# A change to a kernel

A Trainium2 kernel in raw Bass. Each change is traced through the code before it is run; then its result is given, and at the end why.

## The inputs

From the reference program:

~~~python
kernel_name = 'mk_adaln_ffn_d1_seqx_r8_fed4b7'
~~~

The reference program's inputs, by name, type and shape:

~~~text
x: float32 [32, 32, 512]
itok_B_2_6: int32 [32]
L0_cond_W_gate: float32 [1376, 512]
L0_cond_W_up: float32 [1376, 512]
L0_cond_W_down: float32 [512, 1376]
L0_cond_A_gate: float32 [1, 16, 16, 512]
L0_cond_B_gate: float32 [1, 16, 1376, 16]
L0_cond_A_up: float32 [1, 16, 16, 512]
L0_cond_B_up: float32 [1, 16, 1376, 16]
L0_cond_A_down: float32 [1, 16, 16, 1376]
L0_cond_B_down: float32 [1, 16, 512, 16]
L0_ffn_router_weight: float32 [64, 512]
L0_ffn_router_bias: float32 [64]
L0_ffn_expert_bias: float32 [64, 512]
~~~

## The kernel

This version passes the check below. Parts that the changes do not touch are left out, as marked.

~~~python
from contextlib import ExitStack
import concourse.bass as bass
from concourse import mybir
F32 = mybir.dt.float32
F32R = mybir.dt.float32r
I32 = mybir.dt.int32
ALU = mybir.AluOpType
ACT = mybir.ActivationFunctionType
AX_X = mybir.AxisListType.X
P = 128
SEQ = 32
RANK = 16
ADAPTERS = 16
H = 512
F = 1376
E = 64
BATCH = 32
TOKENS = BATCH * SEQ
HC = H // P
FC = -(-F // P)
ROWS = P // RANK
GT = ROWS * SEQ
BT = 512
BLOCKS = TOKENS // BT
assert BLOCKS == 2
GB = BT // GT
BB = BT // SEQ
GROUPS = BLOCKS * GB
TC = BT // P
MATS = 2
GU = MATS * P
A_GU = MATS * HC * RANK
# ... lines 33 to 41 stand in the diff
        self.blk = blk
        self.known = first if pair is None else None
        self.j = first + run
        self.n = blk * FC + first + run
        self.slot = (blk * FC + first) % 2
        self.fills = (blk * FC + first) // 2 + 1 + (0 if pair is None else pair)
        self.first, self.pair = first, pair
    def shift(self, by):
        if self.known is not None and self.known + by >= FC:
            return Step(self.blk + 1, self.known + by - FC)
# ... lines 52 to 58 stand in the diff
        body(Step(blk, head, pair))
        body(Step(blk, head + 1, pair))
    for j in range(FC - tail, FC):
        body(Step(blk, j))
T_ORDER = [(0, 0), (0, 1)]
for _b in range(BLOCKS):
    T_ORDER += [(_b + 1, 0), (_b, 2), (_b + 1, 1)] if _b + 1 < BLOCKS else [(_b, 2)]
def t_count(blk, m):
    return T_ORDER.index((blk, m)) + 1
def build(nc, x_t, adapter, adapter_rows, lane, masks, w_in, a_tab, b_tab, b_down_tab, router_t, router_bias,
          expert_bias, out_t):
    ctx = ExitStack()
    with ctx:
        def sb(name, shape, dt=F32):
            return ctx.enter_context(nc.sbuf_tensor(name, shape, dt))
        def bank(name):
            return ctx.enter_context(nc.psum_tensor(name, [P, 512], F32))
        def sem(name):
            return ctx.enter_context(nc.semaphore(name))
        x_raw = sb("x_raw", [P, HC, BT])
        w_raw = [sb(f"w_raw{s}", [P, HC * GU + H]) for s in range(2)]
        b_raw = [sb(f"b_raw{s}", [P, GB, GU]) for s in range(2)]
        bd_raw = sb("bd_raw", [P, GB, H])
        a_raw = sb("a_raw", [P, BATCH, A_ROW])
        x_s = [[sb(f"x_{k}{b}", [P, HC, BT], F32R) for k in ("hi", "lo")] for b in range(BLOCKS)]
        w_s = [[sb(f"w_{k}{s}", [P, HC * GU + H], F32R) for k in ("hi", "lo")] for s in range(2)]
        b_s = [[sb(f"b_{k}{s}", [P, GB, GU], F32R) for k in ("hi", "lo")] for s in range(2)]
        ad_s = [[sb(f"ad_{k}{s}", [P, BB * RANK], F32R) for k in ("hi", "lo")] for s in range(2)]
        bd_s = [sb(f"bd_{k}", [P, GB, H], F32R) for k in ("hi", "lo")]
        agu_s = [sb(f"agu_{k}", [P, MATS * HC, BB * RANK], F32R) for k in ("hi", "lo")]
        t_s = [[sb(f"t{m}_{k}", [P, BT], F32R) for k in ("hi", "lo")] for m in range(3)]
        act_s = [[sb(f"act_{k}{s}", [P, BT], F32R) for k in ("hi", "lo")] for s in range(2)]
        t_f = sb("t_f", [P, BT])
        silu = sb("silu", [P, BT])
        act_f = sb("act_f", [P, BT])
        down = sb("down", [P, HC, BT])
# ... lines 95 to 114 stand in the diff
        idx_base = sb("idx_base", [P, GROUPS], I32)
        two_chunks = sb("two_chunks", [P, GB], I32)
        idx = [sb(f"idx{s}", [P, GB], I32) for s in range(2)]
        gate_ps = bank("gate_ps")
        up_ps = bank("up_ps")
# ... lines 120 to 127 stand in the diff
        a_loaded = [sem(f"a_loaded{b}") for b in range(BLOCKS)]
        adapter_loaded = sem("adapter_loaded")
        rows_loaded = sem("rows_loaded")
        mask_loaded = sem("mask_loaded")
        small_loaded = sem("small_loaded")
# ... lines 133 to 136 left out
        ones_ready = sem("ones_ready")
        x_hi = sem("x_hi")
        x_lo = sem("x_lo")
        agu_hi = sem("agu_hi")
        agu_lo = sem("agu_lo")
        gu_hi = sem("gu_hi")
        gu_lo = sem("gu_lo")
# ... lines 144 to 146 left out
        bd_lo = sem("bd_lo")
        t_masked = sem("t_masked")
        t_hi = sem("t_hi")
        t_lo = sem("t_lo")
        t_done = sem("t_done")
# ... lines 152 to 157 stand in the diff
        act_lo = sem("act_lo")
        block_done = sem("block_done")
        down_v = sem("down_v")
        down_a = sem("down_a")
        logits_done = sem("logits_done")
        router_step = sem("router_step")
# ... lines 164 to 170 stand in the diff
        scaled_p = sem("scaled_p")
        added_v = sem("added_v")
        added_p = sem("added_p")
        mix_done = sem("mix_done")
        mixed = sem("mixed")
        stored = sem("stored")
        def raw(tile):
            return tile.bitcast(F32)
        block = ctx.enter_context(nc.Block())
# ... lines 180 to 230 stand in the diff
            pool.wait_ge(step_ready, 1)
            pool.wait_ge(idx_ready, 2)
            def gather_b(st):
                if st.reuses():
                    pool.wait_ge(gu_lo, st.n - 1)
                at = idx[st.slot]
                if st.known is not None and st.known < 2:
                    nc.gpsimd.tensor_scalar(at[:, :], idx_base[:, st.blk * GB:(st.blk + 1) * GB], st.known * ADAPTERS * RANK,
                                            None, ALU.add).then_inc(idx_step, 1)
                else:
                    nc.gpsimd.tensor_tensor(at[:, :], at[:, :], two_chunks[:, :], ALU.add).then_inc(idx_step, 1)
                pool.wait_ge(idx_step, st.n + 1)
                pool.sem_inc(idx_taken, 1)
# ... lines 244 to 289 stand in the diff
                act_copy(w_s[s][0][:, 0:HC * GU], w_raw[s][:, 0:HC * GU])
                act.wait_ge(b_loaded[s], 16 * GB * st.fills)
# ... lines 292 to 297 stand in the diff
                act_copy(ad_s[s][0][:, :].rearrange("p (b r) -> p b r", r=RANK), a_down_of(st.blk, st.j)).then_inc(d_hi, 1)
            def t_head(blk, m):
                act.wait_ge(t_masked, t_count(blk, m))
                act_copy(t_s[m][0][:, :], t_f[:, :]).then_inc(t_hi, 1)
# ... lines 302 to 370 stand in the diff
                dve.wait_ge(d_hi, st.n + 1)
                sub(w_s[s][1][:, HC * GU:], w_raw[s][:, HC * GU:], w_s[s][0][:, HC * GU:])
                view = [t[:, :].rearrange("p (b r) -> p b r", r=RANK) for t in ad_s[s]]
                sub(view[1], a_down_of(st.blk, st.j), view[0]).then_inc(d_lo, 1)
            def t_split(src, blk, m):
                if t_count(blk, m) > 1:
                    dve.wait_ge(t_lo, t_count(blk, m) - 1)
                for g in range(GB):
                    cols = slice(g * GT, (g + 1) * GT)
                    last = nc.vector.tensor_tensor(t_f[:, cols], src[:, cols], block_diag, ALU.mult)
# ... lines 381 to 431 stand in the diff
            dve.wait_ge(t_done, 1)
# ... lines 433 to 480 stand in the diff
                pe.matmul(out, w[0], x[0], start=start, stop=False, skip_group_check=True)
                pe.matmul(out, w[0], x[1], start=False, stop=False, skip_group_check=True)
                return pe.matmul(out, w[1], x[0], start=False, stop=stop, skip_group_check=True)
            def both(pair, *at):
                return [t[at] for t in pair]
# ... lines 486 to 496 stand in the diff
                        last = three(aux_ps[:, g * GT:(g + 1) * GT],
                                     both(agu_s, ALLP, m * HC + c, slice(g * P, (g + 1) * P)),
# ... lines 499 to 524 stand in the diff
                pe.wait_ge(act_lo, st.n + 1)
                first = st.known == 0
# ... lines 527 to 539 stand in the diff
                pe.wait_ge(t_lo, t_count(blk, 2))
                for h in range(HC):
                    for g in range(GB):
# ... lines 543 to 588 stand in the diff
                down_step(Step(blk, FC - 1))
# ... lines 590 to 600 stand in the diff
    from concourse import mybir as mb
    from concourse.bass_utils import run_bass_kernel_spmd
    pre = "L0_cond_"
    get = {k: np.ascontiguousarray(v) for k, v in inputs.items()}
    pad = FC * P
# ... lines 606 to 609 left out
    x_t = get["x"].reshape(TOKENS, H).T.reshape(HC, P, TOKENS).transpose(1, 0, 2)
# ... lines 611 to 613 left out
    w_in = np.concatenate([gu, wd], axis=2)
# ... lines 615 to 618 left out
    a_tab = np.concatenate([a_gu, a_down], axis=2)
    b_gu = np.stack([hidden_major(get[pre + k][0].transpose(0, 2, 1), pad).reshape(ADAPTERS * RANK, FC, P)
                     for k in ("B_gate", "B_up")], axis=2)
    b_tab = b_gu.transpose(1, 0, 2, 3).reshape(FC * ADAPTERS * RANK, GU)
    b_down = get[pre + "B_down"][0].transpose(0, 2, 1).reshape(ADAPTERS * RANK, H)
    adapter = get["itok_B_2_6"].reshape(1, BATCH)
    adapter_rows = np.repeat(adapter[0], RANK).reshape(GROUPS, P).T
    lane = (np.arange(P) % RANK).astype(np.int32).reshape(P, 1)
# ... lines 627 to 633 stand in the diff
    arrays = {k: np.ascontiguousarray(v) for k, v in arrays.items()}
    nc = bacc.Bacc("TRN2", target_bir_lowering=False, num_devices=1)
    args = {k: nc.dram_tensor(k, v.shape, mb.dt.from_np(v.dtype), kind="ExternalInput").ap() for k, v in arrays.items()}
    out = nc.dram_tensor("out_t", (P, HC, TOKENS), mb.dt.float32, kind="ExternalOutput").ap()
    build(nc, out_t=out, **args)
    got = run_bass_kernel_spmd(nc, [arrays], core_ids=[0]).results[0]["out_t"]
    return got.transpose(2, 1, 0).reshape(BATCH, SEQ, H)
~~~

## The check

Each version is built for the chip and then run in the instruction-level simulator with its race detector on. The run must end, and the outputs must be finite and agree with the reference within bounds. A version can fail by a data race, a semaphore race, a deadlock, NaN or inf, wrong values, a read of memory that it has not written, or a refusal by the build. The simulator fills memory that was never written with NaN and refuses most reads of bytes that still belong to an earlier tile.

## Change 1, to the kernel above

~~~diff
--- before.py
+++ after.py
@@ -33,9 +33,11 @@
 A_ROW = A_GU + FC * RANK
 ALL = BLOCKS * FC
 LORA_SCALE = 0.5
-HEAD = 3
-TAIL = 2
-RS = 7
+HEAD = (3, 5)
+TAIL = (0, 2)
+RS = 6
+A_POOL = 6
+LOWEST = -3.4028235e38
 class Step:
     def __init__(self, blk, first, pair=None):
         run = 0 if pair is None else 2 * pair
@@ -52,7 +54,8 @@
         return Step(self.blk, self.first + by, self.pair)
     def reuses(self):
         return self.known is None or self.n >= 2
-def steps(eng, blk, body, head=HEAD, tail=TAIL):
+def steps(eng, blk, body, tail=None):
+    head, tail = HEAD[blk], TAIL[blk] if tail is None else tail
     for j in range(head):
         body(Step(blk, j))
     with eng.Fori(0, (FC - head - tail) // 2, 1) as pair:
@@ -95,20 +98,21 @@
         logits = sb("logits", [P, TC, E])
         probs = sb("probs", [P, TC, E])
         rest = sb("rest", [P, TC, E])
-        weights = sb("weights", [P, TC, E])
-        row_max = sb("row_max", [P, TC])
         row_sum = sb("row_sum", [P, TC])
         row_inv = sb("row_inv", [P, TC])
         top8 = sb("top8", [P, TC, 8])
-        w_t = sb("w_t", [E, BT])
+        w_t = sb("w_t", [2 * E, BT], F32R)
         wsum = sb("wsum", [P, BT])
+        ebias = down[:, 0, :]
         mask = sb("mask", [P, GT + P])
         block_diag = mask[:, 0:GT]
         ident = mask[:, GT:GT + P]
-        ones = sb("ones", [E, P])
+        ident_r = sb("ident_r", [P, P], F32R)
+        ones = sb("ones", [2 * E, P], F32R)
         wr = sb("wr", [P, HC, E])
-        rbias = sb("rbias", [P, E])
-        ebias = sb("ebias", [E, H])
+        rbias = sb("rbias", [1, E])
+        ebias_hi = sb("ebias_hi", [2 * E, H], F32R)
+        ebias_lo = sb("ebias_lo", [E, H], F32R)
         lane_sb = sb("lane_sb", [P, 1], I32)
         rows_sb = sb("rows_sb", [P, GROUPS], I32)
         adapter_sb = sb("adapter_sb", [1, BATCH], I32)
@@ -120,8 +124,16 @@
         down_ps = [bank(f"down_ps{h}") for h in range(HC)]
         td_ps = bank("td_ps")
         aux_ps = bank("aux_ps")
+        x_first = sem("x_first")
+        gu_early = [sem(f"gu_early{s}") for s in range(2)]
+        early_hi = sem("early_hi")
+        early_lo = sem("early_lo")
+        a_loaded_p = sem("a_loaded_p")
+        ident_ready = sem("ident_ready")
+        ebias_hi_done = sem("ebias_hi_done")
+        ebias_lo_done = sem("ebias_lo_done")
         x_loaded = [sem(f"x_loaded{b}") for b in range(BLOCKS)]
-        x_again = [sem(f"x_again{b}") for b in range(BLOCKS)]
+        x_again = sem("x_again")
         w_loaded = [sem(f"w_loaded{s}") for s in range(2)]
         b_loaded = [sem(f"b_loaded{s}") for s in range(2)]
         bd_loaded = sem("bd_loaded")
@@ -152,6 +164,7 @@
         gate_done = sem("gate_done")
         up_done = sem("up_done")
         down_done = sem("down_done")
+        td_done = sem("td_done")
         silu_done = sem("silu_done")
         mul_done = sem("mul_done")
         act_hi = sem("act_hi")
@@ -164,7 +177,8 @@
         exp_done = sem("exp_done")
         weights_done = sem("weights_done")
         wt_done = sem("wt_done")
-        wt_copied = sem("wt_copied")
+        wt_hi = sem("wt_hi")
+        wt_lo = sem("wt_lo")
         wsum_done = sem("wsum_done")
         wsum_copied = sem("wsum_copied")
         scaled_v = sem("scaled_v")
@@ -180,51 +194,52 @@
         @block.sync
         def _(sp):
             sp.dma_start(adapter_sb[:, :], adapter).then_inc(adapter_loaded, 16)
-            sp.dma_start(rows_sb[:, :], adapter_rows).then_inc(rows_loaded, 16)
-            sp.dma_start(lane_sb[:, :], lane).then_inc(rows_loaded, 16)
-            sp.dma_start(x_raw[:, :, :], x_t[:, :, 0:BT]).then_inc(x_loaded[0], 16)
+            sp.dma_start(x_raw[:, 0:1, :], x_t[:, 0:1, 0:BT]).then_inc(x_first, 16)
+            def w_row(j):
+                return w_in[bass.ds(j, 1), :, :].rearrange("a p n -> (a p) n")
             def load_w(st):
                 if st.reuses():
                     sp.wait_ge(d_lo, st.n - 1)
-                sp.dma_start(w_raw[st.slot][:, :], w_in[bass.ds(st.j, 1), :, :].rearrange("a p n -> (a p) n")).then_inc(w_loaded[st.slot], 16)
-            def load_a(blk, b):
-                which = sp.value_load(adapter_sb[0:1, bass.ds(b, 1)], min_val=0, max_val=ADAPTERS - 1)
-                sp.dma_start(a_raw[:, bass.ds(b, 1), :].rearrange("p b n -> p (b n)"),
-                             a_tab[bass.ds(which, 1), :, :].rearrange("a p n -> (a p) n")).then_inc(a_loaded[blk], 16)
-            load_w(Step(0, 0))
-            load_w(Step(0, 1))
+                sp.dma_start(w_raw[st.slot][:, :], w_row(st.j)).then_inc(w_loaded[st.slot], 16)
+            def load_a(start, count, loaded):
+                which = [sp.value_load(adapter_sb[0:1, bass.ds(start + k, 1)], min_val=0, max_val=ADAPTERS - 1)
+                         for k in range(count)]
+                for k in range(count):
+                    sp.dma_start(a_raw[:, bass.ds(start + k, 1), :].rearrange("p b n -> p (b n)"),
+                                 a_tab[bass.ds(which[k], 1), :, :].rearrange("a p n -> (a p) n")).then_inc(loaded, 16)
+            sp.dma_start(w_raw[0][:, 0:HC * GU], w_in[0, :, 0:HC * GU]).then_inc(gu_early[0], 16)
+            sp.dma_start(rows_sb[:, :], adapter_rows).then_inc(rows_loaded, 16)
+            sp.dma_start(lane_sb[:, :], lane).then_inc(rows_loaded, 16)
+            sp.dma_start(x_raw[:, 1:, :], x_t[:, 1:, 0:BT]).then_inc(x_loaded[0], 16)
+            sp.dma_start(w_raw[1][:, 0:HC * GU], w_in[1, :, 0:HC * GU]).then_inc(gu_early[1], 16)
+            sp.wait_ge(adapter_loaded, 16)
+            with sp.Fori(0, 2, 1) as part:
+                load_a((BB - A_POOL) // 2 * part, (BB - A_POOL) // 2, a_loaded[0])
             sp.dma_start(mask[:, :], masks).then_inc(mask_loaded, 16)
-            sp.wait_ge(adapter_loaded, 16)
-            with sp.Fori(0, BB, 1) as b:
-                load_a(0, b)
-            for dst, src in ((wr[:, :, :], router_t), (rbias[:, :], router_bias), (ebias[:, :], expert_bias)):
+            for s in range(2):
+                sp.dma_start(w_raw[s][:, HC * GU:], w_in[s, :, HC * GU:]).then_inc(w_loaded[s], 16)
+            load_w(Step(0, 2))
+            for dst, src in ((wr[:, :, :], router_t), (rbias[:, :], router_bias), (ebias[0:E, :], expert_bias),
+                             (ebias[E:2 * E, :], expert_bias)):
                 sp.dma_start(dst, src).then_inc(small_loaded, 16)
-            sp.wait_ge(x_lo, 1)
+            sp.wait_ge(early_lo, HC)
             sp.dma_start(x_raw[:, :, :], x_t[:, :, BT:2 * BT]).then_inc(x_loaded[1], 16)
-            load_w(Step(0, 2))
-            with sp.Fori(BB, BATCH, 1) as b:
-                load_a(1, b)
             with sp.Fori(0, (FC - 3) // 2, 1) as pair:
                 load_w(Step(0, 3, pair))
                 load_w(Step(0, 4, pair))
+                load_a(BB + 4 * pair, 4, a_loaded[1])
             load_w(Step(1, 0))
-            sp.wait_ge(x_lo, 2)
-            sp.dma_start(x_raw[:, :, :], x_t[:, :, 0:BT]).then_inc(x_again[0], 16)
+            sp.wait_ge(x_lo, 1)
+            sp.dma_start(x_raw[:, :, :], x_t[:, :, 0:BT]).then_inc(x_again, 16)
             with sp.Fori(0, (FC - 1) // 2, 1) as pair:
                 load_w(Step(1, 1, pair))
                 load_w(Step(1, 2, pair))
             for blk in range(BLOCKS):
+                result = down if blk == BLOCKS - 1 else x_raw
                 for h in range(HC):
                     sp.wait_ge(mixed, blk * HC + h + 1)
-                    sp.dma_start(out_t[:, h:h + 1, blk * BT:(blk + 1) * BT], x_raw[:, h:h + 1, :]).then_inc(stored, 16)
-                if blk == 0:
-                    sp.wait_ge(stored, HC * 16)
-                    sp.dma_start(x_raw[:, :, :], x_t[:, :, BT:2 * BT]).then_inc(x_again[1], 16)
+                    sp.dma_start(out_t[:, h:h + 1, blk * BT:(blk + 1) * BT], result[:, h:h + 1, :]).then_inc(stored, 16)
             sp.wait_ge(stored, BLOCKS * HC * 16)
-        def residual(tt, blk, h, sem_scaled, sem_added, wait, count):
-            tt(down[:, h, :], down[:, h, :], wsum[:, :], ALU.mult).then_inc(sem_scaled, 1)
-            wait(sem_scaled, count)
-            tt(x_raw[:, h, :], x_raw[:, h, :], down[:, h, :], ALU.add).then_inc(sem_added, 1)
         @block.gpsimd
         def _(pool):
             nc.gpsimd.memset(two_chunks[:, :], 2 * ADAPTERS * RANK).then_inc(step_ready, 1)
@@ -244,46 +259,72 @@
                 for g in range(GB):
                     pool.indirect_dma_start(b_raw[st.slot][:, g, :], None, b_tab[:, :],
                                             bass.IndirectOffsetOnAxis(ap=at[:, g:g + 1], axis=0)).then_inc(b_loaded[st.slot], 16)
-            def sum_residual(blk):
-                pool.wait_ge(wsum_copied, blk + 1)
-                pool.wait_ge(down_a, 2 * blk + 2)
-                pool.wait_ge(x_again[blk], 16)
-                for h in (2, 3):
-                    residual(nc.gpsimd.tensor_tensor, blk, h, scaled_p, added_p, pool.wait_ge, 2 * blk + h - 1)
+            def load_a(start, count):
+                which = [pool.value_load(adapter_sb[0:1, bass.ds(start + k, 1)], min_val=0, max_val=ADAPTERS - 1)
+                         for k in range(count)]
+                for k in range(count):
+                    pool.dma_start(a_raw[:, bass.ds(start + k, 1), :].rearrange("p b n -> p (b n)"),
+                                   a_tab[bass.ds(which[k], 1), :, :].rearrange("a p n -> (a p) n")).then_inc(a_loaded_p, 16)
+            def scale_rows(blk, h):
+                nc.gpsimd.tensor_tensor(down[:, h, :], down[:, h, :], wsum[:, :], ALU.mult).then_inc(scaled_p, 1)
+            def body(st):
+                if st.known == 1 and st.blk == 0:
+                    pool.wait_ge(adapter_loaded, 16)
+                    with pool.Fori(0, 2, 1) as part:
+                        load_a(BB - A_POOL + A_POOL // 2 * part, A_POOL // 2)
+                gather_b(st)
+                if st.known == 1:
+                    if st.blk:
+                        pool.wait_ge(bd_lo, st.blk)
+                    for g in range(GB):
+                        col = st.blk * GB + g
+                        pool.indirect_dma_start(bd_raw[:, g, :], None, b_down_tab[:, :],
+                                                bass.IndirectOffsetOnAxis(ap=idx_base[:, col:col + 1], axis=0)).then_inc(bd_loaded, 16)
+                if st.blk and st.known == 4:
+                    pool.wait_ge(wsum_copied, st.blk)
+                    pool.wait_ge(down_a, 2 * st.blk)
+                    pool.wait_ge(down_v, 2 * st.blk)
+                    pool.wait_ge(x_again, 16)
+                    for h in range(HC):
+                        scale_rows(st.blk - 1, h)
+                        pool.wait_ge(scaled_p, h + 1)
+                        nc.gpsimd.tensor_tensor(x_raw[:, h, :], x_raw[:, h, :], down[:, h, :], ALU.add).then_inc(added_p, 1)
             for blk in range(BLOCKS):
-                def body(st):
-                    gather_b(st)
-                    if st.known == 1:
-                        if st.blk:
-                            pool.wait_ge(bd_lo, st.blk)
-                        for g in range(GB):
-                            col = st.blk * GB + g
-                            pool.indirect_dma_start(bd_raw[:, g, :], None, b_down_tab[:, :],
-                                                    bass.IndirectOffsetOnAxis(ap=idx_base[:, col:col + 1], axis=0)).then_inc(bd_loaded, 16)
-                    if st.blk and st.known == 4:
-                        sum_residual(st.blk - 1)
-                steps(pool, blk, body, head=5)
-            sum_residual(BLOCKS - 1)
+                steps(pool, blk, body, tail=0)
+            pool.wait_ge(wsum_copied, BLOCKS)
+            pool.wait_ge(down_a, 2 * BLOCKS)
+            pool.wait_ge(down_v, 2 * BLOCKS)
+            for h in (2, 3):
+                scale_rows(BLOCKS - 1, h)
         def act_copy(dst, src):
             return nc.scalar.activation(dst, src, ACT.Copy)
         def a_down_of(blk, j):
             return a_raw[:, blk * BB:(blk + 1) * BB, bass.ds(A_GU + j * RANK, RANK)]
-        def a_gu_of(blk, k):
-            return a_raw[:, blk * BB:(blk + 1) * BB, k * RANK:(k + 1) * RANK]
+        def a_gu_of(blk, m):
+            at = a_raw[:, blk * BB:(blk + 1) * BB, m * HC * RANK:(m + 1) * HC * RANK]
+            return at.rearrange("p b (c r) -> p c b r", r=RANK)
+        def agu_at(k, m):
+            return agu_s[k][:, m * HC:(m + 1) * HC, :].rearrange("p c (b r) -> p c b r", r=RANK)
+        def gate_bank(st):
+            return down_ps[2] if st.known == 1 and st.blk == 0 else gate_ps
+        def up_bank(st):
+            return down_ps[3] if st.known == 1 and st.blk == 0 else up_ps
         @block.scalar
         def _(act):
-            def split_x(blk):
-                act.wait_ge(x_loaded[blk], 16)
-                act_copy(x_s[blk][0][:, :, :], x_raw[:, :, :]).then_inc(x_hi, 1)
             def split_agu(blk):
-                act.wait_ge(a_loaded[blk], 16 * BB)
+                act.wait_ge(a_loaded[blk], 16 * (BB if blk else BB - A_POOL))
                 if blk:
                     act.wait_ge(t_done, 2 * blk)
-                for k in range(MATS * HC):
-                    last = act_copy(agu_s[0][:, k, :].rearrange("p (b r) -> p b r", r=RANK), a_gu_of(blk, k))
-                last.then_inc(agu_hi, 1)
+                if not blk:
+                    act.wait_ge(a_loaded_p, 16 * A_POOL)
+                for m in range(MATS):
+                    act_copy(agu_at(0, m), a_gu_of(blk, m)).then_inc(agu_hi, 1)
             def split_gu(st):
                 s, n = st.slot, st.n
+                if not st.reuses():
+                    act.wait_ge(b_loaded[s], 16 * GB)
+                    act_copy(b_s[s][0][:, :, :], b_raw[s][:, :, :]).then_inc(gu_hi, 1)
+                    return
                 act.wait_ge(w_loaded[s], 16 * st.fills)
                 if st.reuses():
                     act.wait_ge(up_done, n - 1)
@@ -292,6 +333,7 @@
                 act_copy(b_s[s][0][:, :, :], b_raw[s][:, :, :]).then_inc(gu_hi, 1)
             def split_d(st):
                 s, n = st.slot, st.n
+                act.wait_ge(w_loaded[s], 16 * st.fills)
                 if st.reuses():
                     act.wait_ge(down_done, n - 1)
                 act_copy(w_s[s][0][:, HC * GU:], w_raw[s][:, HC * GU:])
@@ -302,69 +344,80 @@
             def router_exp(blk):
                 act.wait_ge(router_step, RS * blk + 3)
                 nc.scalar.activation(probs[:, :, :], logits[:, :, :], ACT.Exp).then_inc(exp_done, 1)
-            def copy_wt(blk):
+            def head_wt(blk):
                 act.wait_ge(wt_done, blk + 1)
-                act_copy(w_t[:, :], aux_ps[0:E, :]).then_inc(wt_copied, 1)
+                act_copy(w_t[0:E, :], aux_ps[0:E, :]).then_inc(wt_hi, 1)
             def copy_wsum(blk):
                 act.wait_ge(wsum_done, blk + 1)
-                act_copy(wsum[:, :], aux_ps[:, :]).then_inc(wsum_copied, 1)
-            split_x(0)
+                act_copy(wsum[:, :], (aux_ps if blk < BLOCKS - 1 else td_ps)[:, :]).then_inc(wsum_copied, 1)
+            act.wait_ge(x_first, 16)
+            for c in range(HC):
+                if c == 1:
+                    act.wait_ge(x_loaded[0], 16)
+                act_copy(x_s[0][0][:, c, :], x_raw[:, c, :])
+                if c == 0:
+                    act.wait_ge(gu_early[0], 16)
+                act_copy(w_s[0][0][:, c * GU:(c + 1) * GU], w_raw[0][:, c * GU:(c + 1) * GU]).then_inc(early_hi, 1)
+            act.wait_ge(gu_early[1], 16)
+            act_copy(w_s[1][0][:, 0:HC * GU], w_raw[1][:, 0:HC * GU]).then_inc(early_hi, 1)
             split_gu(Step(0, 0))
             split_agu(0)
             t_head(0, 0)
             t_head(0, 1)
+            split_gu(Step(0, 1))
             for blk in range(BLOCKS):
                 def body(st):
+                    if st.blk and st.known == 2:
+                        copy_wsum(st.blk - 1)
                     split_d(st)
-                    if not (st.blk == BLOCKS - 1 and st.known == FC - 1):
+                    if not (st.known == FC - 1 or st.known == 0 and not st.blk):
                         split_gu(st.shift(1))
                     act.wait_ge(gate_done, st.n + 1)
-                    nc.scalar.activation(silu[:, :], gate_ps[:, :], ACT.Silu).then_inc(silu_done, 1)
+                    nc.scalar.activation(silu[:, :], gate_bank(st)[:, :], ACT.Silu).then_inc(silu_done, 1)
                     act.wait_ge(mul_done, st.n + 1)
                     act_copy(act_s[st.slot][0][:, :], act_f[:, :]).then_inc(act_hi, 1)
-                    if st.blk == 0 and st.known == 1:
-                        split_x(1)
                     if st.blk == 0 and st.known == 2:
-                        split_agu(1)
+                        act.wait_ge(x_loaded[1], 16)
+                        act_copy(x_s[1][0][:, :, :], x_raw[:, :, :]).then_inc(x_hi, 1)
+                        act.wait_ge(small_loaded, 64)
+                        act.wait_ge(mask_loaded, 16)
+                        act_copy(ebias_hi[:, :], ebias[:, :]).then_inc(ebias_hi_done, 1)
+                        act_copy(ident_r[:, :], ident).then_inc(ident_ready, 1)
                     if st.known == 2:
                         act.wait_ge(bd_loaded, 16 * GB * (st.blk + 1))
                         if st.blk:
-                            act.wait_ge(block_done, st.blk)
+                            act.wait_ge(block_done, HC * st.blk)
                         act_copy(bd_s[0][:, :, :], bd_raw[:, :, :]).then_inc(bd_hi, 1)
                     if st.blk and st.known == 0:
                         router_exp(st.blk - 1)
                     if st.blk and st.known == 1:
-                        copy_wt(st.blk - 1)
-                        copy_wsum(st.blk - 1)
+                        head_wt(st.blk - 1)
                 steps(act, blk, body)
                 if blk + 1 < BLOCKS:
+                    split_agu(blk + 1)
                     t_head(blk + 1, 0)
                 t_head(blk, 2)
                 if blk + 1 < BLOCKS:
                     t_head(blk + 1, 1)
-                act.wait_ge(block_done, blk + 1)
-                for h in (2, 3):
+                for h in (0, 2):
+                    act.wait_ge(block_done, HC * blk + h + 1)
                     act_copy(down[:, h, :], down_ps[h][:, :]).then_inc(down_a, 1)
             router_exp(BLOCKS - 1)
-            copy_wt(BLOCKS - 1)
+            head_wt(BLOCKS - 1)
             copy_wsum(BLOCKS - 1)
         @block.vector
         def _(dve):
             def sub(dst, src, head):
                 return nc.vector.tensor_tensor(dst, src, raw(head), ALU.subtract)
-            def split_x(blk):
-                dve.wait_ge(x_hi, blk + 1)
-                sub(x_s[blk][1][:, :, :], x_raw[:, :, :], x_s[blk][0][:, :, :]).then_inc(x_lo, 1)
             def split_agu(blk):
-                dve.wait_ge(agu_hi, blk + 1)
-                for k in range(MATS * HC):
-                    view = [t[:, k, :].rearrange("p (b r) -> p b r", r=RANK) for t in agu_s]
-                    last = sub(view[1], a_gu_of(blk, k), view[0])
-                last.then_inc(agu_lo, 1)
+                for m in range(MATS):
+                    dve.wait_ge(agu_hi, MATS * blk + m + 1)
+                    sub(agu_at(1, m), a_gu_of(blk, m), agu_at(0, m)).then_inc(agu_lo, 1)
             def split_gu(st):
                 s = st.slot
                 dve.wait_ge(gu_hi, st.n + 1)
-                sub(w_s[s][1][:, 0:HC * GU], w_raw[s][:, 0:HC * GU], w_s[s][0][:, 0:HC * GU])
+                if st.reuses():
+                    sub(w_s[s][1][:, 0:HC * GU], w_raw[s][:, 0:HC * GU], w_s[s][0][:, 0:HC * GU])
                 sub(b_s[s][1][:, :, :], b_raw[s][:, :, :], b_s[s][0][:, :, :]).then_inc(gu_lo, 1)
             def split_d(st):
                 s = st.slot
@@ -381,51 +434,48 @@
                 last.then_inc(t_masked, 1)
                 dve.wait_ge(t_hi, t_count(blk, m))
                 sub(t_s[m][1][:, :], t_f[:, :], t_s[m][0][:, :]).then_inc(t_lo, 1)
-            def tokens_experts(v):
-                return v.unsqueeze(2).to_broadcast([P, TC, E])
             def router(blk):
                 base = RS * blk
+                sums = aux_ps[:, 0:TC * E].rearrange("p (c e) -> p c e", e=E)
                 dve.wait_ge(logits_done, blk + 1)
-                dve.wait_ge(small_loaded, 48)
-                nc.vector.tensor_tensor(logits[:, :, :], aux_ps[:, 0:TC * E].rearrange("p (c e) -> p c e", e=E),
-                                        rbias[:, :].unsqueeze(1).to_broadcast([P, TC, E]), ALU.add).then_inc(router_step, 1)
+                for c in range(TC):
+                    last = nc.vector.max(top8[:, c, :], sums[:, c, :])
+                last.then_inc(router_step, 1)
                 dve.wait_ge(router_step, base + 1)
-                nc.vector.tensor_reduce(row_max[:, :], logits[:, :, :], AX_X, ALU.max).then_inc(router_step, 1)
-                dve.wait_ge(router_step, base + 2)
-                nc.vector.tensor_tensor(logits[:, :, :], logits[:, :, :], tokens_experts(row_max[:, :]),
+                nc.vector.tensor_tensor(logits[:, :, :], sums, top8[:, :, 0:1].to_broadcast([P, TC, E]),
                                         ALU.subtract).then_inc(router_step, 1)
+                for c in range(TC):
+                    last = nc.vector.match_replace(rest[:, c, :], top8[:, c, :], sums[:, c, :], LOWEST)
+                last.then_inc(router_step, 1)
+                dve.wait_ge(router_step, base + 3)
+                nc.vector.tensor_tensor(rest[:, :, :], sums, rest[:, :, :], ALU.not_equal).then_inc(router_step, 1)
                 dve.wait_ge(exp_done, blk + 1)
+                nc.vector.tensor_reduce(row_sum[:, :], probs[:, :, :], AX_X, ALU.add).then_inc(router_step, 1)
+                dve.wait_ge(router_step, base + 5)
+                nc.vector.reciprocal(row_inv[:, :], row_sum[:, :]).then_inc(router_step, 1)
+                dve.wait_ge(router_step, base + RS)
                 for c in range(TC):
-                    nc.vector.max(top8[:, c, :], probs[:, c, :])
-                nc.vector.tensor_reduce(row_sum[:, :], probs[:, :, :], AX_X, ALU.add).then_inc(router_step, 1)
-                dve.wait_ge(router_step, base + 4)
-                nc.vector.reciprocal(row_inv[:, :], row_sum[:, :]).then_inc(router_step, 1)
-                for c in range(TC):
-                    last = nc.vector.match_replace(rest[:, c, :], top8[:, c, :], probs[:, c, :], 0.0)
-                last.then_inc(router_step, 1)
-                dve.wait_ge(router_step, base + 6)
-                nc.vector.tensor_tensor(rest[:, :, :], probs[:, :, :], rest[:, :, :], ALU.subtract).then_inc(router_step, 1)
-                dve.wait_ge(router_step, base + RS)
-                nc.vector.tensor_tensor(weights[:, :, :], rest[:, :, :], tokens_experts(row_inv[:, :]),
-                                        ALU.mult).then_inc(weights_done, 1)
-            def sum_residual(blk):
-                dve.wait_ge(wsum_copied, blk + 1)
-                dve.wait_ge(x_again[blk], 16)
-                for h in (0, 1):
-                    residual(nc.vector.tensor_tensor, blk, h, scaled_v, added_v, dve.wait_ge, 2 * blk + h + 1)
+                    nc.vector.scalar_tensor_tensor(probs[:, c, :], probs[:, c, :], row_inv[:, c:c + 1], rest[:, c, :],
+                                                   ALU.mult, ALU.mult).then_inc(weights_done, 1)
+            def rest_wt(blk):
+                dve.wait_ge(wt_hi, blk + 1)
+                nc.vector.tensor_tensor(w_t[E:2 * E, :], aux_ps[0:E, :], raw(w_t[0:E, :]), ALU.subtract).then_inc(wt_lo, 1)
             def mix(blk, h):
                 dve.wait_ge(mix_done, blk * HC + h + 1)
-                if h < 2:
-                    dve.wait_ge(added_v, 2 * blk + h + 1)
-                else:
-                    dve.wait_ge(added_p, 2 * blk + h - 1)
+                dve.wait_ge(added_p, h + 1)
                 nc.vector.tensor_tensor(x_raw[:, h, :], aux_ps[:, :], x_raw[:, h, :], ALU.add).then_inc(mixed, 1)
             dve.wait_ge(rows_loaded, 32)
             nc.vector.tensor_scalar(rows_sb[:, :], rows_sb[:, :], RANK, None, ALU.mult).then_inc(idx_ready, 1)
-            nc.vector.memset(ones[:, :], 1.0).then_inc(ones_ready, 1)
+            nc.vector.memset(raw(ones[:, :]), 1.0).then_inc(ones_ready, 1)
             dve.wait_ge(idx_ready, 1)
             nc.vector.tensor_tensor(idx_base[:, :], rows_sb[:, :], lane_sb[:, :].to_broadcast([P, GROUPS]), ALU.add).then_inc(idx_ready, 1)
-            split_x(0)
+            for c in range(HC):
+                dve.wait_ge(early_hi, c + 1)
+                sub(x_s[0][1][:, c, :], x_raw[:, c, :], x_s[0][0][:, c, :])
+                at = slice(c * GU, (c + 1) * GU)
+                sub(w_s[0][1][:, at], w_raw[0][:, at], w_s[0][0][:, at]).then_inc(early_lo, 1)
+            dve.wait_ge(early_hi, HC + 1)
+            sub(w_s[1][1][:, 0:HC * GU], w_raw[1][:, 0:HC * GU], w_s[1][0][:, 0:HC * GU]).then_inc(early_lo, 1)
             split_gu(Step(0, 0))
             split_agu(0)
             dve.wait_ge(mask_loaded, 16)
@@ -433,48 +483,66 @@
             t_split(aux_ps, 0, 0)
             dve.wait_ge(t_done, 2)
             t_split(aux_ps, 0, 1)
+            split_gu(Step(0, 1))
             for blk in range(BLOCKS):
                 def body(st):
+                    if st.blk and st.known == 3:
+                        mix(st.blk - 1, 2)
+                    split_d(st)
+                    if not (st.known == FC - 1 or st.known == 0 and not st.blk):
+                        split_gu(st.shift(1))
                     if st.blk and st.known == 2:
-                        sum_residual(st.blk - 1)
-                    split_d(st)
-                    if not (st.blk == BLOCKS - 1 and st.known == FC - 1):
-                        split_gu(st.shift(1))
+                        mix(st.blk - 1, 0)
+                    if st.blk and st.known == 3:
+                        mix(st.blk - 1, 3)
                     dve.wait_ge(silu_done, st.n + 1)
                     dve.wait_ge(up_done, st.n + 1)
                     if st.known is None or st.n >= 1:
                         dve.wait_ge(act_lo, st.n)
-                    nc.vector.tensor_tensor(act_f[:, :], up_ps[:, :], silu[:, :], ALU.mult).then_inc(mul_done, 1)
+                    nc.vector.tensor_tensor(act_f[:, :], up_bank(st)[:, :], silu[:, :], ALU.mult).then_inc(mul_done, 1)
                     dve.wait_ge(act_hi, st.n + 1)
                     sub(act_s[st.slot][1][:, :], act_f[:, :], act_s[st.slot][0][:, :]).then_inc(act_lo, 1)
-                    if st.blk == 0 and st.known == 1:
-                        split_x(1)
                     if st.blk == 0 and st.known == 2:
-                        split_agu(1)
+                        dve.wait_ge(x_hi, 1)
+                        sub(x_s[1][1][:, :, :], x_raw[:, :, :], x_s[1][0][:, :, :]).then_inc(x_lo, 1)
+                        dve.wait_ge(ebias_hi_done, 1)
+                        sub(ebias_lo[:, :], ebias[0:E, :], ebias_hi[0:E, :]).then_inc(ebias_lo_done, 1)
                     if st.known == 2:
                         dve.wait_ge(bd_hi, st.blk + 1)
                         sub(bd_s[1][:, :, :], bd_raw[:, :, :], bd_s[0][:, :, :]).then_inc(bd_lo, 1)
                     if st.blk and st.known == 0:
                         router(st.blk - 1)
+                    if st.blk and st.known == 1:
+                        rest_wt(st.blk - 1)
                     if st.blk and st.known == 2:
-                        for h in range(HC):
-                            mix(st.blk - 1, h)
+                        mix(st.blk - 1, 1)
                 steps(dve, blk, body)
+                if blk + 1 < BLOCKS:
+                    split_agu(blk + 1)
                 if blk + 1 < BLOCKS:
                     dve.wait_ge(t_done, 2 * blk + 3)
                     t_split(aux_ps, blk + 1, 0)
-                dve.wait_ge(down_done, FC * (blk + 1))
+                dve.wait_ge(td_done, GB * FC * (blk + 1))
                 t_split(td_ps, blk, 2)
                 if blk + 1 < BLOCKS:
                     dve.wait_ge(t_done, 2 * blk + 4)
                     t_split(aux_ps, blk + 1, 1)
-                dve.wait_ge(block_done, blk + 1)
-                for h in (0, 1):
+                for h in (1, 3):
+                    dve.wait_ge(block_done, HC * blk + h + 1)
                     nc.vector.tensor_copy(down[:, h, :], down_ps[h][:, :]).then_inc(down_v, 1)
-            router(BLOCKS - 1)
-            sum_residual(BLOCKS - 1)
+            blk = BLOCKS - 1
+            router(blk)
+            rest_wt(blk)
+            dve.wait_ge(wsum_copied, BLOCKS)
+            dve.wait_ge(down_a, 2 * BLOCKS)
             for h in range(HC):
-                mix(BLOCKS - 1, h)
+                if h < 2:
+                    nc.vector.tensor_tensor(down[:, h, :], down[:, h, :], wsum[:, :], ALU.mult).then_inc(scaled_v, 1)
+                    dve.wait_ge(scaled_v, h + 1)
+                else:
+                    dve.wait_ge(scaled_p, HC * blk + h - 1)
+                dve.wait_ge(mix_done, HC * blk + h + 1)
+                nc.vector.tensor_tensor(down[:, h, :], down_ps[h][:, :], down[:, h, :], ALU.add).then_inc(mixed, 1)
         @block.tensor
         def _(pe):
             def three(out, w, x, start=False, stop=False):
@@ -486,11 +554,12 @@
             ALLP = slice(None)
             def a_x(blk, m):
                 if m == 0:
-                    pe.wait_ge(agu_lo, blk + 1)
-                    pe.wait_ge(x_lo, blk + 1)
+                    pe.wait_ge(agu_lo, MATS * blk + 1)
                     if blk:
+                        pe.wait_ge(x_lo, blk)
                         pe.wait_ge(t_masked, t_count(blk - 1, 1))
                 else:
+                    pe.wait_ge(agu_lo, MATS * blk + 2)
                     pe.wait_ge(t_masked, t_count(blk, 0))
                 for g in range(GB):
                     for c in range(HC):
@@ -499,26 +568,49 @@
                                      both(x_s[blk], ALLP, c, slice(g * GT, (g + 1) * GT)),
                                      start=(c == 0), stop=(c == HC - 1))
                 last.then_inc(t_done, 1)
-            def project(blk, m, s, out):
-                for c in range(HC):
-                    at = c * GU + m * P
-                    three(out[:, :], both(w_s[s], ALLP, slice(at, at + P)), both(x_s[blk], ALLP, c, ALLP), start=(c == 0))
+            def w_x(blk, m, s, out, c):
+                at = c * GU + m * P
+                three(out[:, :], both(w_s[s], ALLP, slice(at, at + P)), both(x_s[blk], ALLP, c, ALLP), start=(c == 0))
+            def b_a_x(m, s, out):
                 for g in range(GB):
                     cols = slice(g * GT, (g + 1) * GT)
                     last = three(out[:, cols], both(b_s[s], ALLP, g, slice(m * P, (m + 1) * P)), both(t_s[m], ALLP, cols),
                                  stop=(g == GB - 1))
                 return last
-            def gate_up(st):
+            def project(blk, m, s, out):
+                for c in range(HC):
+                    w_x(blk, m, s, out, c)
+                return b_a_x(m, s, out)
+            def gate(st):
                 pe.wait_ge(gu_lo, st.n + 1)
                 if st.known == 0:
                     pe.wait_ge(t_lo, t_count(st.blk, 1))
-                later = st.known is None or st.n >= 1
-                if later:
-                    pe.wait_ge(silu_done, st.n)
+                pe.wait_ge(silu_done, st.n)
                 project(st.blk, 0, st.slot, gate_ps).then_inc(gate_done, 1)
-                if later:
-                    pe.wait_ge(mul_done, st.n)
+            def up(st):
+                pe.wait_ge(mul_done, st.n)
                 project(st.blk, 1, st.slot, up_ps).then_inc(up_done, 1)
+            def first_steps():
+                for j in range(2):
+                    st = Step(0, j)
+                    for c in range(HC):
+                        if c == 0 or j == 0:
+                            pe.wait_ge(early_lo, (c if j == 0 else HC) + 1)
+                        w_x(0, 0, st.slot, gate_bank(st), c)
+                        w_x(0, 1, st.slot, up_bank(st), c)
+                a_x(0, 0)
+                a_x(0, 1)
+                for j in range(2):
+                    st = Step(0, j)
+                    pe.wait_ge(gu_lo, j + 1)
+                    if j == 0:
+                        pe.wait_ge(t_lo, t_count(0, 0))
+                    b_a_x(0, st.slot, gate_bank(st)).then_inc(gate_done, 1)
+                    if j == 0:
+                        pe.wait_ge(t_lo, t_count(0, 1))
+                    b_a_x(1, st.slot, up_bank(st)).then_inc(up_done, 1)
+                pe.wait_ge(silu_done, 2)
+                pe.wait_ge(mul_done, 2)
             def down_step(st):
                 s = st.slot
                 pe.wait_ge(d_lo, st.n + 1)
@@ -527,13 +619,13 @@
                 if first and st.blk:
                     pe.wait_ge(down_v, 2 * st.blk)
                     pe.wait_ge(down_a, 2 * st.blk)
+                for g in range(GB):
+                    cols = slice(g * GT, (g + 1) * GT)
+                    three(td_ps[:, cols], both(ad_s[s], ALLP, slice(g * P, (g + 1) * P)), both(act_s[s], ALLP, cols),
+                          start=first and g == 0).then_inc(td_done, 1)
                 for h in range(HC):
                     at = HC * GU + h * P
-                    three(down_ps[h][:, :], both(w_s[s], ALLP, slice(at, at + P)), both(act_s[s], ALLP, ALLP), start=first)
-                for g in range(GB):
-                    cols = slice(g * GT, (g + 1) * GT)
-                    last = three(td_ps[:, cols], both(ad_s[s], ALLP, slice(g * P, (g + 1) * P)), both(act_s[s], ALLP, cols),
-                                 start=first and g == 0)
+                    last = three(down_ps[h][:, :], both(w_s[s], ALLP, slice(at, at + P)), both(act_s[s], ALLP, ALLP), start=first)
                 last.then_inc(down_done, 1)
             def b_down(blk):
                 pe.wait_ge(bd_lo, blk + 1)
@@ -543,46 +635,62 @@
                         cols = slice(g * GT, (g + 1) * GT)
                         last = three(down_ps[h][:, cols], both(bd_s, ALLP, g, slice(h * P, (h + 1) * P)), both(t_s[2], ALLP, cols),
                                      stop=True)
-                last.then_inc(block_done, 1)
+                    last.then_inc(block_done, 1)
             def router_logits(blk):
-                pe.wait_ge(down_v, 2 * blk + 2)
-                pe.wait_ge(down_a, 2 * blk + 2)
-                pe.wait_ge(small_loaded, 48)
-                for t in range(TC):
-                    for c in range(HC):
+                pe.wait_ge(small_loaded, 64)
+                pe.wait_ge(ones_ready, 1)
+                pe.matmul(aux_ps[:, 0:TC * E].rearrange("p (t e) -> p t e", e=E), raw(ones[0:1, :]), rbias[:, :].rearrange("a (o e) -> a o e", o=1).to_broadcast([1, TC, E]),
+                          start=True, stop=False, skip_group_check=True)
+                for c in range(HC):
+                    pe.wait_ge((down_a, down_v)[c % 2], 2 * blk + c // 2 + 1)
+                    for t in range(TC):
                         last = pe.matmul(aux_ps[:, t * E:(t + 1) * E], down[:, c, t * P:(t + 1) * P], wr[:, c, :],
-                                         start=(c == 0), stop=(c == HC - 1))
+                                         start=False, stop=(c == HC - 1), skip_group_check=True)
                 last.then_inc(logits_done, 1)
             def turn_weights(blk):
-                pe.wait_ge(weights_done, blk + 1)
                 for t in range(TC):
-                    last = pe.transpose(aux_ps[0:E, t * P:(t + 1) * P], weights[:, t, :], ident)
+                    pe.wait_ge(weights_done, TC * blk + t + 1)
+                    last = pe.transpose(aux_ps[0:E, t * P:(t + 1) * P], probs[:, t, :], ident)
                 last.then_inc(wt_done, 1)
-            def weight_sums(blk):
-                pe.wait_ge(wt_copied, blk + 1)
-                pe.wait_ge(ones_ready, 1)
-                pe.matmul(aux_ps[:, :], ones[:, :], w_t[:, :], start=True, stop=True).then_inc(wsum_done, 1)
-            def bias_mix(blk, h):
+            def weight_sums(blk, out):
+                pe.wait_ge(wt_lo, blk + 1)
+                pe.matmul(out[:, :], ones[:, :], w_t[:, :], start=True, stop=True).then_inc(wsum_done, 1)
+            def bias_mix(h, out, start):
+                cols = slice(h * P, (h + 1) * P)
+                pe.matmul(out[:, :], ebias_hi[:, cols], w_t[:, :], start=start, stop=False, skip_group_check=True)
+                pe.matmul(out[:, :], ebias_lo[:, cols], w_t[0:E, :], start=False, stop=True,
+                          skip_group_check=True).then_inc(mix_done, 1)
+            def mix_earlier(blk, h):
                 if h == 0:
                     pe.wait_ge(wsum_copied, blk + 1)
+                    pe.wait_ge(ebias_lo_done, 1)
                 else:
                     pe.wait_ge(mixed, blk * HC + h)
-                pe.matmul(aux_ps[:, :], ebias[:, h * P:(h + 1) * P], w_t[:, :], start=True, stop=True).then_inc(mix_done, 1)
-            a_x(0, 0)
-            a_x(0, 1)
+                bias_mix(h, aux_ps, True)
+            first_steps()
             for blk in range(BLOCKS):
                 def body(st):
-                    gate_up(st)
-                    if st.known != 0:
-                        down_step(st.shift(-1))
-                    elif st.blk:
+                    if st.blk == 0 and st.known == 0:
+                        return
+                    early = st.blk == 0 and st.known == 1
+                    if not early:
+                        gate(st)
+                    if st.blk and st.known in (2, 3):
+                        mix_earlier(st.blk - 1, 0 if st.known == 2 else 3)
+                    if not early:
+                        up(st)
+                    if st.blk and st.known == 0:
                         router_logits(st.blk - 1)
                     if st.blk and st.known == 1:
                         turn_weights(st.blk - 1)
-                        weight_sums(st.blk - 1)
                     if st.blk and st.known == 2:
-                        for h in range(HC):
-                            bias_mix(st.blk - 1, h)
+                        mix_earlier(st.blk - 1, 1)
+                    if st.known != 0:
+                        down_step(st.shift(-1))
+                    if st.blk and st.known == 1:
+                        weight_sums(st.blk - 1, aux_ps)
+                    if st.blk and st.known == 2:
+                        mix_earlier(st.blk - 1, 2)
                 steps(pe, blk, body, tail=0)
                 if blk + 1 < BLOCKS:
                     a_x(blk + 1, 0)
@@ -590,11 +698,16 @@
                 if blk + 1 < BLOCKS:
                     a_x(blk + 1, 1)
                 b_down(blk)
-            router_logits(BLOCKS - 1)
-            turn_weights(BLOCKS - 1)
-            weight_sums(BLOCKS - 1)
+            blk = BLOCKS - 1
+            router_logits(blk)
+            pe.wait_ge(ident_ready, 1)
             for h in range(HC):
-                bias_mix(BLOCKS - 1, h)
+                pe.matmul(down_ps[h][:, :], ident_r[:, :], x_s[blk][0][:, h, :], start=True, stop=False, skip_group_check=True)
+                pe.matmul(down_ps[h][:, :], ident_r[:, :], x_s[blk][1][:, h, :], start=False, stop=False, skip_group_check=True)
+            turn_weights(blk)
+            weight_sums(blk, td_ps)
+            for h in range(HC):
+                bias_mix(h, down_ps[h], False)
 def kernel(**inputs):
     import numpy as np
     import concourse.bacc as bacc
@@ -627,7 +740,7 @@
     row, col = np.arange(P)[:, None], np.arange(GT)[None, :]
     masks = np.concatenate([np.where(row // RANK == col // SEQ, LORA_SCALE, 0.0), np.eye(P)], axis=1).astype(np.float32)
     router_t = get["L0_ffn_router_weight"].T.reshape(HC, P, E).transpose(1, 0, 2)
-    router_bias = np.broadcast_to(get["L0_ffn_router_bias"], (P, E))
+    router_bias = get["L0_ffn_router_bias"].reshape(1, E)
     arrays = dict(x_t=x_t, adapter=adapter, adapter_rows=adapter_rows, lane=lane, masks=masks, w_in=w_in, a_tab=a_tab,
                   b_tab=b_tab, b_down_tab=b_down, router_t=router_t, router_bias=router_bias,
                   expert_bias=get["L0_ffn_expert_bias"])
~~~

### Trace

1. Inventory, in diff order.
   - Constants: HEAD/TAIL become per-block tuples, RS is 6, and A_POOL and LOWEST are new.
   - `steps` indexes them.
   - Buffers: `weights` and `row_max` go. `w_t` becomes [128,512] F32R. `ebias` aliases `down[:,0,:]`. `ident_r`, `ebias_hi` and `ebias_lo` are added, `ones` is F32R, `rbias` is [1,E].
   - Semaphores: x_first, gu_early, early_hi/lo, a_loaded_p, ident_ready, ebias_*_done, td_done, wt_hi/lo; x_again is single.
   - SP: split first loads, adapter loads in groups.
   - Pool: six adapter rows, all residual work of block 0, half of block 1's scaling.
   - ACT/DVE: early x/w split, batched agu, new router, mixes spread over steps 2 and 3.
   - PE: `first_steps` borrows down_ps[2] and [3]; td before down; bias by matmul; last block sums in down_ps and td_ps.
   - Host: router_bias is (1,E).

2. Steps, with FC=11. Block 0 runs 3+2*4+0=11. Block 1 runs 5+2*2+2=11, and with tail=0 5+2*3=11. Last trip of block 0: `Step(0,4,3).shift(1)` is Step(0,5,3), with n=11, slot 1 and fills 3+3=6. Step(1,0) gives n=11, slot 1 and fills 11//2+1=6. They agree, so dropping block 0's known tail loses nothing. Step 1's `split_gu` is done before the loop and skipped at known 0.

3. SBUF bytes per partition. x_raw 8192, w_raw 12288, b_raw 4096, bd_raw 4096, a_raw 32*304*4=38912, x_s 32768, w_s 24576, b_s 8192, ad_s 4096, bd_s 8192, agu_s 16384, t_s 12288, act_s 8192, t_f/silu/act_f 6144, down 8192 reach 196608. Then logits/probs/rest 3072, w_t and wsum 4096, mask 1536, ident_r and ones 1024, wr 1024, rbias 256, ebias_hi/lo 4096, top8 128 reach 211840. Small tiles padded to 32 bytes add under 400, giving about 212230. The usable figure is about 208 KiB, about 212,800. It fits narrowly.

4. Loads. a_loaded[0] gets 2 trips of 5 at starts 0 and 5, which is 10. Pool adds 3+3 at 10 and 13. ACT waits 160 and 96. a_loaded[1] gets 4 trips of 4 from 16, so 256. Can w_raw[0] be refilled too soon? `load_w(Step(0,2))` waits d_lo 1, which DVE raises after the early w sub and split_d(0). The second x_raw load waits early_lo 4, after every x sub. small_loaded has four DMAs and its waits use 64.

5. First steps. PE waits early_lo 1..4 for slot 0 and 5 for slot 1. The x_lo sub lacks its own increment but precedes the w sub on DVE, a strict FIFO queue, and the increment sits on the later engine instruction. Step 1 accumulates in down_ps[2]/[3]; `gate_bank`/`up_bank` choose the same banks on ACT and DVE. Does down_step(0), which starts those banks, collide with their readers? `pe.wait_ge(silu_done, 2)` and `mul_done, 2` stand before it. ACT reaches silu 1 only past split_gu(2), needing up_done 1, w_loaded[0]=32 (d_lo 1) and the gather (gu_lo 1); all precede PE's wait, so there is no cycle.

6. w_s reuse: split_gu(2) overwrites after up_done 1, which PE raises after step 0's last product. split_gu(3) waits up_done 2. split_d(n) waits down_done n-1; that increment is still on the last matmul of a step, td coming earlier.

7. Block boundary. T_ORDER is (0,0),(0,1),(1,0),(0,2),(1,1),(1,2). a_x(1,0) waits agu_lo 3, x_lo 1, t_masked 2; DVE waits t_done 3. td_done is 2 per step, so 22 marks block 0. DVE then reads td_ps while PE writes down_ps, other banks. block_done is 4 per block; ACT takes h=0,2 and DVE h=1,3, matching PE's `(down_a, down_v)[c % 2]` with c//2+1. The next td write waits down_v 2.

8. ebias alias. DMAs fill 128 rows of down[:,0]. ACT and DVE read them at step 2 of block 0; ACT writes down[:,0] only at block end, after mul_done values that DVE raises past its ebias sub. Ordered.

9. Router. Increments: max 1, subtract 2, match_replace 3, not_equal 4, reduce 5, reciprocal 6. Exp waits 6*blk+3; the mask product waits base+6. Each DVE operation has at most one PSUM tensor beside SBUF ones. Top logits equal top probabilities since exp is increasing, and rest becomes 1 for the eight selected entries, so the product equals the old subtraction times row_inv. weights_done is 4 per block, and PE waits TC*blk+t+1. The bias matmul, K=1 over 256 columns, starts the bank; the others accumulate with start=False, so no bits are cleared between t groups.

10. w_t: rows 0..63 hold heads and rows 64..127 remainders. `ones` over 128 rows sums both. ebias_hi repeated over both halves plus ebias_lo times the head keeps the needed terms. The DVE write at partition 64 has both inputs starting at 0. Is `memset(raw(ones...))` refused as an F32R operand? The value 1.0 is exact; the Trainium skill does not state a producer rule, so this stays a residual risk.

11. Spread mixes in block 1 (n=11+known). Pool scales at known 4 after gather n=15, needing gu_lo 14. DVE at known 2 does split_gu(14), reaching 15, before mix(0), so added_p 1 is reachable. Pool needs wsum_copied 1, from ACT at the head of known 2; wsum_done comes from PE at the end of known 1, after wt_lo. PE known 2: gate, mix 0, up, mix 1 (mixed 1), down_step(12), mix 2 (mixed 2). DVE raises mixed 2 after the product of n=13, whose up is already issued. DVE known 3: mix 2 gives mixed 3, then split_d(14) needs down_done 13, already issued by PE; split_gu(15) needs gather 15, issued before pool's scaling. PE's mix 3 waits mixed 3. No cycle.

12. aux_ps reuse: the last router's start matmul follows up(15)'s mul_done wait, which DVE raises after mix 3. Rewriting wsum and down in block 1 follows added_p 4 by the same chain.

13. Last block. Router waits cover down_a 4 and down_v 4, so the identity matmuls may start down_ps[h]; td_ps was read before down_v. ident_r times x_hi and x_lo rebuilds x, then bias_mix adds with start=False. Pool raises scaled_p 5 and 6; DVE waits 4+h-1 = 5, 6. mix_done waits are 5..8. SP stores `down` after mixed 5..8 and waits stored 128.

14. Weighing: no fault was found. The riskiest access is the borrowed down_ps[2]/[3], closed by `pe.wait_ge(silu_done, 2)` and `pe.wait_ge(mul_done, 2)`; the narrow SBUF total and the F32 memset of an F32R tile come next. The forecast is that the version should pass.

Verdict before the run: it passes the check (chance of passing: 84 in 100).

### Result

The version passed the check.

## Why change 1 passed

A near version deadlocked:

~~~text
DeadlockException: Deadlock detected!
simulate(): machine quiescent with 8 timeline(s) still parked — deadlock:
  Core 0: DVE waits for ACT, ACT waits for SP, SP waits for DVE.
  The program has branches, so an instruction said to be still to come may never run.
  Core 0: DVE is stuck at I-1067 (TensorTensor, kernel.py:411): gu_hi (Sem132) is 3 and must be >= 4. ACT I-724 (Activation, kernel.py:300) would add 1, but comes 2 instructions after I-721, where ACT is stuck; 10 more instructions would add to it.
[cut]
~~~

From that version to this one:

~~~diff
--- before.py
+++ after.py
@@ -223,5 +223,5 @@
                              (ebias[E:2 * E, :], expert_bias)):
                 sp.dma_start(dst, src).then_inc(small_loaded, 16)
-            sp.wait_ge(x_lo, 1)
+            sp.wait_ge(early_lo, HC)
             sp.dma_start(x_raw[:, :, :], x_t[:, :, BT:2 * BT]).then_inc(x_loaded[1], 16)
             with sp.Fori(0, (FC - 3) // 2, 1) as pair:
@@ -230,5 +230,5 @@
                 load_a(BB + 4 * pair, 4, a_loaded[1])
             load_w(Step(1, 0))
-            sp.wait_ge(x_lo, 2)
+            sp.wait_ge(x_lo, 1)
             sp.dma_start(x_raw[:, :, :], x_t[:, :, 0:BT]).then_inc(x_again, 16)
             with sp.Fori(0, (FC - 1) // 2, 1) as pair:
~~~

The most fragile place is SP's second load of `x_raw`. Block 0's four x and w chunks are split under `early_hi`/`early_lo`, so `x_lo` is raised once only, by DVE's split of block 1's x at step 2. That split needs `x_loaded[1]`, which the load itself raises.

The near version put `sp.wait_ge(x_lo, 1)` before the load. SP parks there, so `load_w(Step(0, 3, pair))` behind it is never issued. ACT's `split_gu` for n=3 needs `w_loaded[1]` at 16*2=32 and likely stands there at I-721. DVE's `split_gu` for n=3 needs `gu_hi` 4 and sees 3, as the message says, and its `x_lo` increment comes later in the same body. This matches DVE to ACT to SP to DVE. Its later `sp.wait_ge(x_lo, 2)` could never be met by one increment (not run that far).

Here `sp.wait_ge(early_lo, HC)` stands instead. The fourth increment follows DVE's last block 0 x subtraction, and each `early_hi` wait puts ACT's reads of `x_raw` earlier still. Nothing behind that count needs the load. The reload for the residual then waits `x_lo` 1, the real single count. The rule, that a wait may not depend on work queued behind it, comes from the code and the message.

On a chip. No chip run of this version is shown, and a pass in the simulator leaves that open.

The trace in hindsight. The forecast was right. Step 4 touched the deciding line, "The second x_raw load waits early_lo 4", but tested it only for overwriting too soon. It did not ask whether SP could reach a cycle there, nor check the later `x_lo` 1 wait before the `x_again` load; step 7 used `x_lo` 1 only for PE. The recount of the SBUF total (211840 plus 384 bytes of small tiles, 212224), the trip counts, and the `td_done`, `mixed` and `scaled_p` values agrees. The pass settles the open doubt of step 10 about the F32 memset of an F32R tile, and the narrow space sum of step 3, for the build and simulator.

To carry over. When part of a split moves to a new semaphore, recount the increments left on the old one, and check each remaining wait both for overwriting and for an increment that needs work queued behind that wait.
